# A change to a kernel

A Trainium2 kernel in Tile. Each change is traced through the code before it is run; then its result is given, and at the end why.

## The inputs

From the reference program:

~~~python
kernel_name = 'mk_adj_resnorm_d4_adj_64_5ca39a'
~~~

The reference program's inputs, by name, type and shape:

~~~text
x: float32 [8, 2048, 64]
adj: float32 [2048, 2048]
L0_gnn_embedding: float32 [2048, 16]
L0_gnn_weight: float32 [16, 3, 64, 64]
L0_gnn_bias: float32 [16, 64]
L1_gnn_H: float32 [2048, 64]
L1_gnn_W: float32 [64, 64]
L1_gnn_W_ind: float32 [64, 64]
L1_gnn_a_node: float32 [64]
L1_gnn_a_gn: float32 [64]
L1_gnn_a_ge: float32 [64]
L1_gnn_fcW: float32 [64, 128]
L1_gnn_fcb: float32 [128]
L1_gnn_av: float32 [128]
L2_gnn_weight_self: float32 [64, 64]
L2_gnn_weight_neighbor: float32 [64, 64]
L2_gnn_bias: float32 [64]
L3_gnn_W: float32 [64, 64]
~~~

## The kernel

This version passes the check below. Parts that the changes do not touch are left out, as marked.

~~~python
from contextlib import ExitStack, contextmanager
import concourse.bass as bass
from concourse import mybir
import concourse.tile as tile
from concourse.masks import make_identity
from concourse._compat import with_exitstack
F32 = mybir.dt.float32
F32R = mybir.dt.float32r
AF = mybir.ActivationFunctionType
ALU = mybir.AluOpType
AX = mybir.AxisListType
PSUM = bass.MemoryType.PSUM
DRAM = bass.MemoryType.DRAM
B, N, C, E, D, K, J = 8, 2048, 64, 64, 16, 3, 128
P = 128
NT = N // P
NQ, QW = 4, 512
NP = B // 2
BC = B * C
# ... lines 20 to 33 left out
def r_(ap):
    return ap.bitcast(F32R)
@with_exitstack
def kernel_body(
# ... lines 38 to 41 left out
    at: bass.AP,
# ... lines 43 to 61 left out
):
    nc = tc.nc
    const = ctx.enter_context(tc.tile_pool(name="const", bufs=1))
    ident = const.tile([P, P], F32, tag="ident", name="ident")
    make_identity(nc, ident)
    ones = const.tile([P, P], F32, tag="ones", name="ones")
    nc.vector.memset(ones, 1.0)
# ... lines 69 to 72 left out
    cols_of = {
        k: const.tile([P, NT], F32, tag=k, name=k)
        for k in ("s1", "s2", "sdeg", "dinv", "dinv2", "sdinv")
# ... lines 76 to 86 left out
    def layernorm(ln, r, dst, name, swap=False, mhalf=None):
# ... lines 88 to 94 left out
        nc.scalar.activation(sq, r, AF.Square, scale=C ** -0.5)
# ... lines 96 to 98 left out
        if mhalf is not None:
# ... lines 100 to 116 left out
    def transpose(dst, src):
        nc.tensor.matmul(dst, src, ident, start=True, stop=True, is_transpose=True)
# ... lines 119 to 128 left out
    def poly_sum(ps_p, srcs, w_sb, emb_sb, j, ncols, r3):
        for bq in range(2):
            for dq in range(4):
                pp = ps_p.tile([P, 2, 2, 4 * C], F32, tag="pp", name=f"pp_{j}_{bq}_{dq}")
                for pl in range(2):
                    for k, src in enumerate(srcs):
                        for h in range(2):
                            rs = slice(h * 64, (h + 1) * 64)
# ... lines 137 to 152 left out
    def program_order():
        traced = nc.cur_bb.bb.instructions
        before = traced[-1]
        yield
        start = next(k for k in reversed(range(len(traced))) if traced[k] is before) + 1
        last = {}
        for ins in traced[start:]:
            if ins.engine in (
                mybir.EngineType.PE, mybir.EngineType.DVE, mybir.EngineType.Activation,
                mybir.EngineType.Pool,
            ):
                if ins.engine in last:
                    tc.add_manual_dep(
                        ins, last[ins.engine].name,
                        mybir.DependencyInfo(
                            mybir.DependencyClass.NoSync, mybir.DependencyReason.DATA
                        ),
                        reason="program_order",
                    )
                last[ins.engine] = ins
# ... lines 173 to 181 left out
    def lists_flag(box, tot, pm, w, an, avc):
# ... lines 183 to 185 left out
        part = box[:, NT:2 * NT + E + 3]
        nc.vector.memset(part, 0.0)
        nc.vector.tensor_scalar(part[:, 0:NT], cnt, -3.0, 0.0, op0=ALU.add, op1=ALU.max)
        yield
        nc.vector.tensor_reduce(
            part[:, NT:NT + E], pm.rearrange("p t e -> p e t"), AX.X, ALU.add
# ... lines 192 to 194 left out
        nc.vector.tensor_reduce(part[:, NT + E:NT + E + 1], cnt, AX.X, ALU.add)
        nc.vector.scalar_tensor_tensor(
            part[:, NT + E + 1:NT + E + 2], avc, -1.0, avc, op0=ALU.mult, op1=ALU.max
        )
        yield
        sq = part[0:C, NT + E + 2:NT + E + 3]
        prod = box[0:C, 108:108 + C]
        nc.vector.tensor_tensor(prod, w[0:C], an[0:C], ALU.mult)
        nc.vector.tensor_reduce(sq, prod, AX.X, ALU.add)
        nc.vector.tensor_tensor(sq, sq, sq, ALU.mult)
        yield
        tot = tot()[:, 0:NT + E + 3]
        nc.tensor.matmul(tot, ones, part, start=True, stop=True)
        good = box[:, 172:172 + NT + E + 3]
        for lo, hi, bound, op in (
            (0, NT, 128.5, ALU.is_lt),
            (NT, NT + E, 0.5, ALU.is_gt),
            (NT + E, NT + E + 1, 0.5, ALU.is_lt),
            (NT + E + 1, NT + E + 2, 40.0, ALU.is_lt),
            (NT + E + 2, NT + E + 3, 25.0, ALU.is_lt),
        ):
            nc.vector.tensor_scalar(good[:, lo:hi], tot[:, lo:hi], bound, None, op0=op)
        yield
        nc.vector.tensor_reduce(fine, good, AX.X, ALU.min)
    scr = ctx.enter_context(tc.tile_pool(name="scr", bufs=1, space=DRAM))
    masks = [scr.tile([P, NT, P], F32, tag=f"m{j}", name=f"mask_{j}") for j in range(NT)]
    kept = [scr.tile([P, BC], F32, tag=f"k{j}", name=f"kept_{j}") for j in range(NT)]
    s_row = scr.tile([1, N], F32, tag="s_row", name="s_row")
    lists = {
        k: [scr.tile(shape, F32, tag=f"{k}{q}", name=f"{k}_{q}") for q in range(NQ)]
        for k, shape in (
            ("oh01", [P, QW]), ("oh23", [P, QW]), ("S", [P, 4, P]), ("pT", [E, QW])
        )
    }
    kept_i = [
        [scr.tile([P, BC], F32, tag=f"i{j}_{k}", name=f"kept_i_{j}_{k}") for k in range(2)]
        for j in range(NT - 3)
    ]
    def memberships(pre, ps, pm, fcw_sb, fcb_sb, fcg_sb):
        nc.sync.dma_start(pm, hyp.rearrange("(t p) e -> p t e", p=P))
        order01 = pre.tile([P, 1], F32, tag="order01", name="order01")
        nc.vector.memset(order01[0:64], 1.0)
        nc.vector.memset(order01[64:128], 2.0)
        tri = pre.tile([E, 2, E], F32, tag="tri", name="tri")
        for h in range(2):
            nc.gpsimd.affine_select(
                out=r_(tri[:, h, :]), in_=ones[0:E, 0:E], compare_op=ALU.is_ge, fill=0.0,
                base=0, pattern=[[1, E]], channel_multiplier=-1,
            )
        ltri = pre.tile([P, P], F32, tag="ltri", name="ltri")
        nc.gpsimd.affine_select(
            out=ltri, in_=ones, compare_op=ALU.is_gt, fill=0.0, base=0,
            pattern=[[1, P]], channel_multiplier=-1,
        )
        iota = pre.tile([P, 2, P], F32, tag="iota", name="iota")
        nc.gpsimd.iota(
            iota[:, 0, :], pattern=[[1, P]], base=0, channel_multiplier=0,
            allow_small_or_imprecise_dtypes=True,
        )
        nc.gpsimd.tensor_scalar(iota[:, 1, :], iota[:, 0, :], 4.0, None, op0=ALU.add)
        cnt3, base3, end3 = (
            pre.tile([P, NT], F32, tag=k, name=k) for k in ("cnt3", "base3", "end3")
        )
        yield
        nc.vector.tensor_scalar(pm, pm, 0.0, None, op0=ALU.is_gt)
        yield
# ... lines 261 to 267 stand in the diff
        )
        yield
        nc.vector.tensor_copy(base3, pb[:, 0:NT])
        nc.vector.tensor_tensor(end3, base3, cnt3, ALU.add)
        nc.vector.tensor_tensor(fcg_sb, fcb_sb, pb[:, NT:NT + 1], ALU.subtract)
        for q in range(NQ):
            raw = pre.tile([P, QW], F32, tag="pT_raw", name=f"pT_raw_{q}")
            for h in range(2):
                nc.sync.dma_start(raw[h * 64:(h + 1) * 64], hypt[:, q * QW:(q + 1) * QW])
            pT = pre.tile([P, QW], F32, tag="pT", name=f"pT_{q}")
# ... lines 278 to 284 stand in the diff
            yield
            pfm = raw
            nc.vector.tensor_tensor(pfm, pf, pT, ALU.mult)
            oh01 = pre.tile([P, QW], F32, tag="oh01", name=f"oh01_{q}")
            nc.vector.tensor_scalar(r_(oh01), pfm, order01, None, op0=ALU.is_equal)
            nc.sync.dma_start(lists["oh01"][q], oh01)
            oh23 = pre.tile([P, QW], F32, tag="oh23", name=f"oh23_{q}")
            nc.vector.tensor_scalar(r_(oh23[0:64]), pfm[0:64], 3.0, None, op0=ALU.is_equal)
            S = pre.tile([P, 4, P], F32, tag="S", name=f"S_{q}")
            yield
# ... lines 295 to 301 stand in the diff
                nc.vector.tensor_scalar(
                    r_(S[:, t, :]), iota[:, 0, :], base3[:, j:j + 1], None, op0=ALU.is_ge
                )
                nc.vector.scalar_tensor_tensor(
                    r_(S[:, t, :]), iota[:, 0, :], end3[:, j:j + 1], S[:, t, :],
                    op0=ALU.is_lt, op1=ALU.mult,
                )
                yield
                rk = pre.tile([P, 2, E], F32, tag="rk", name=f"rk_{j}")
                for h in range(2):
                    nc.vector.scalar_tensor_tensor(
                        r_(rk[:, h, :]), sm[:, 0:E], base3[:, j:j + 1], pm[:, j, :],
                        op0=ALU.add, op1=ALU.mult,
                    )
                yield
                nc.tensor.matmul(
                    sm[:, P:2 * P], r_(rk.rearrange("p h e -> p (h e)")), r_(S[:, t, :]),
                    start=True, stop=True,
                )
                yield
                nc.vector.tensor_tensor(
                    r_(oh23[64:128, cols]), sm[64:128, P:2 * P], iota[64:128, 1, :], ALU.is_equal
                )
            nc.sync.dma_start(lists["oh23"][q], oh23)
            nc.sync.dma_start(lists["S"][q], S)
            yield
# ... lines 328 to 334 stand in the diff
                raw = rawp.tile([P, 2, QW], F32, tag="raw", name=f"xraw_{g}_{h}")
                lo = g * QW + h * 2 * P
                nc.sync.dma_start(
                    raw, xn[lo:lo + 2 * P, :].rearrange("(t p) c -> p t c", p=P)
                )
                for t in range(2):
                    j = 4 * g + 2 * h + t
                    nc.scalar.copy(r_(x_hi[:, j, :]), raw[:, t, :])
                    nc.vector.tensor_tensor(
# ... lines 344 to 391 stand in the diff
                            nc.tensor.matmul(
                                sp[:, jj:jj + 1], sb[0:1, j * P:(j + 1) * P], ones[0:1, 0:1],
# ... lines 394 to 409 stand in the diff
    def layer1(
        stack, own, wts, fcw_sb, fcb_sb, av_sb, fcg_sb, vecs, pm, es, hgr, aggp, agg_st, h_sb,
        i_hi, i_lo, mask_tile, times_mask,
    ):
        l1 = stack.enter_context(tc.tile_pool(name="fl1", bufs=1))
        minus1 = l1.tile([P, 1], F32, tag="minus1", name="minus1")
        nc.vector.memset(minus1, -1.0)
        mhalf = l1.tile([P, B], F32, tag="mhalf", name="mhalf")
        nc.vector.memset(mhalf, -0.5)
        oh01 = l1.tile([P, N], F32, tag="oh01", name="oh01")
        oh23 = l1.tile([P, N], F32, tag="oh23", name="oh23")
        S = l1.tile([P, NT, P], F32, tag="S", name="S")
        agg_hi, agg_lo = (
            l1.tile([P, BC], F32, tag=f"agg{i}", name=f"agg_{i}") for i in range(2)
        )
        ext = l1.tile([P, 2, 2, B], F32, tag="ext", name="ext")
        with tc.tile_pool(name="fa", bufs=2) as fa:
            pT = fa.tile([E, N], F32, tag="pT", name="pT", bufs=1)
            for q in range(NQ):
                cols = slice(q * QW, (q + 1) * QW)
                nc.sync.dma_start(pT[:, cols], lists["pT"][q])
                nc.sync.dma_start(oh01[:, cols], lists["oh01"][q])
                nc.sync.dma_start(S[:, 4 * q:4 * q + 4, :], lists["S"][q])
                nc.sync.dma_start(oh23[:, cols], lists["oh23"][q])
            stage1 = ExitStack()
            ps_tr, ps_mm = (
                stage1.enter_context(tc.tile_pool(name=n, bufs=k, space=PSUM))
                for n, k in (("ftr", 1), ("fmm", 1))
            )
            with program_order():
                md = fa.tile([P, NT, 2, E], F32, tag="md", name="md", bufs=1)
                for q in range(NQ):
                    t = slice(4 * q, 4 * q + 4)
                    nc.gpsimd.tensor_copy(
                        md[:, t], pm[:, t].unsqueeze(2).to_broadcast([P, 4, 2, E])
                    )
                denp = ps_tr.tile([P, B], F32, tag="den", name="denp")
                for j in range(NT):
                    nc.tensor.matmul(
                        denp, md[:, j].rearrange("p h e -> p (h e)"), es[:, j, :],
                        start=j == 0, stop=j == NT - 1,
                    )
                rden = fa.tile([P, B], F32, tag="rden", name="rdene", bufs=1)
                nc.vector.tensor_scalar(rden, denp, TINY, None, op0=ALU.max)
                nc.vector.reciprocal(rden, rden)
                agg = fa.tile([P, BC], F32, tag="hs", name="agg", bufs=3)
                nc.vector.tensor_tensor(b_view(agg), b_view(aggp), bcast(rden), ALU.mult)
                he = fa.tile([P, BC], F32, tag="xT", name="he")
                nc.scalar.activation(he, agg, AF.Exp)
                nagg_hi, nagg_lo = (
                    own.tile([P, BC], F32, tag=f"b0_{k}", name=f"nagg_{k}") for k in (11, 15)
                )
                def halves(hi, lo, f, c):
                    s = slice(0 if c else 64, P)
                    nc.vector.tensor_scalar(r_(hi[s]), agg[s], f, c, op0=ALU.mult, op1=ALU.add)
                    full = fa.tile([P, BC], F32, tag="full", name="full", bufs=1)
                    nc.vector.tensor_scalar(full[s], agg[s], f, c, op0=ALU.mult, op1=ALU.add)
                    nc.vector.tensor_tensor(r_(lo[s]), full[s], hi[s], ALU.subtract)
                nc.vector.tensor_scalar(he, he, 1.0, -1.0, op0=ALU.min, op1=ALU.add)
                nc.vector.tensor_tensor(he, he, agg, ALU.max)
                tr = ps_tr.tile([P, NP, P], F32, tag="tr", name="trhe")
                for pr in range(NP):
                    transpose(tr[:, pr, :], he[:, pr * P:(pr + 1) * P])
                heT = fa.tile([P, NP * P], F32, tag="hs", name="heT", bufs=3)
                nc.scalar.copy(heT, tr.rearrange("p r c -> p (r c)"))
                halves(agg_hi, agg_lo, 1.0, 1.0)
                fc = ps_mm.tile([P, 2, QW], F32, tag="mm", name="fche")
                for h in range(2):
                    rs = slice(h * 64, (h + 1) * 64)
# ... lines 479 to 486 left out
                sp = ps_tr.tile([P, QW], F32, tag="sm", name="sep")
                for b in range(B):
                    nc.tensor.matmul(
                        sp[:, b:b + 1], th[:, b % 2, (b // 2) * P:(b // 2 + 1) * P], av_sb,
# ... lines 491 to 493 left out
                nc.vector.tensor_scalar(ese, sp[:, 0:B], TOP, None, op0=ALU.min)
# ... lines 495 to 497 left out
                nc.vector.tensor_copy(r_(ese2[:, 0, :]), ese)
                nc.vector.tensor_tensor(r_(ese2[:, 1, :]), ese, ese2[:, 0, :], ALU.subtract)
                dn = ps_tr.tile([P, NT, 2, B], F32, tag="tr", name="dnp")
                for j in range(NT):
                    nc.tensor.matmul(
                        dn[:, j].rearrange("p k b -> p (k b)"), r_(pT[0:E, j * P:(j + 1) * P]),
                        r_(ese2[0:E].rearrange("p k b -> p (k b)")), start=True, stop=True,
                    )
                for h in range(2):
                    s = slice(h * 64, (h + 1) * 64)
# ... lines 508 to 530 left out
        ps_g = stack.enter_context(tc.tile_pool(name="fg", bufs=1, space=PSUM))
        ps_m = stack.enter_context(tc.tile_pool(name="fm", bufs=2, space=PSUM))
        ps_s = stack.enter_context(tc.tile_pool(name="fs", bufs=1, space=PSUM))
        ps_acc = stack.enter_context(tc.tile_pool(name="fi", bufs=1, space=PSUM))
        ps_fc = stack.enter_context(tc.tile_pool(name="ff", bufs=1, space=PSUM))
        extv = ext.rearrange("p u k b -> p (u k b)")
        def units(j, dst):
            cols = slice(j * P, (j + 1) * P)
            sm = ps_s.tile([P, QW], F32, tag="sm", name=f"sx_{j}")
            for i in range(2):
                nc.tensor.matmul(
                    sm[:, P + 32 * i:P + 32 * i + 32], (oh01, oh23)[i][:, cols], extv,
                    start=True, stop=True,
                )
            nc.tensor.matmul(
                sm[:, P + 64:P + 80], S[:, j, :], hgr[:, j].rearrange("p k b -> p (k b)"),
                start=True, stop=True,
            )
            transpose(sm[:, 0:P], S[:, j, :])
            yield "sx"
            ST = small("ST", f"ST_{j}", (P, P), 3)
            nc.scalar.copy(ST, sm[:, 0:P])
            ex = small("ex", f"ex_{j}", (P, 5, 2, B))
            nc.scalar.copy(ex.rearrange("p u k b -> p (u k b)"), sm[:, P:P + 80])
# ... lines 555 to 565 left out
            nc.scalar.activation(tau, gate, AF.Tanh, scale=0.5)
            tau3 = small("tau3", f"tau3_{j}")
            nc.scalar.activation(tau3, tau[:, 3, :], AF.Copy, bias=1.0)
# ... lines 569 to 577 left out
            for i in range(2):
                gp = ps_g.tile([P, 2, BC], F32, tag="g", name=f"gp_{j}_{i}")
                for u in range(2):
                    rs = slice(u * 64, (u + 1) * 64)
                    for part in (agg_hi, agg_lo):
                        nc.tensor.matmul(
                            gp[:, u, :], r_((oh01, oh23)[i][rs, cols]), r_(part[rs]),
                            start=part is agg_hi, stop=part is agg_lo,
# ... lines 586 to 592 left out
                nc.vector.scalar_tensor_tensor(
                    d[:, 0:n], h_sb[:, j, :].unsqueeze(1).to_broadcast([P, n, BC]), 1.0,
                    gp[:, 0:n], op0=ALU.add, op1=ALU.subtract,
# ... lines 596 to 604 left out
                if i == 0:
                    dp = ps_m.tile([P, BC], F32, tag="m", name=f"dp_{j}")
                    nc.tensor.matmul(dp, S[:, j, :], h_sb[:, j, :], start=True, stop=False)
                    for part in (nagg_hi, nagg_lo):
                        nc.tensor.matmul(
                            dp, r_(oh23[64:128, cols]), r_(part[64:128]),
                            start=False, stop=part is nagg_lo,
                        )
                    yield "dp"
                    for b in range(B):
                        bc = slice(b * C, (b + 1) * C)
                        nc.scalar.activation(
                            d2[:, 1, bc], dp[:, bc], AF.Copy, scale=tau3[:, b:b + 1]
# ... lines 618 to 636 left out
        def industry(j):
            a = mask_tile(mjp, j, "l1")
            acc = ps_acc.tile([P, BC], F32, tag="acc", name=f"ind_{j}")
            for mt in range(NT):
                times_mask(acc, a, i_hi, i_lo, mt)
                if mt % 2 == 1:
                    yield "i"
            sdeg = cols_of["sdeg"][:, j:j + 1]
            ind = row("ind", f"ind_{j}")
            nc.scalar.activation(ind, acc, AF.Copy, scale=sdeg)
# ... lines 647 to 649 left out
            nc.vector.scalar_tensor_tensor(
                dlt, acc, sdeg, g_of[j], op0=ALU.mult, op1=ALU.subtract
# ... lines 652 to 654 left out
        def mix_and_norm(j):
# ... lines 656 to 663 left out
            for i, src in enumerate((g, ind)):
                mv = ps_m.tile([P, BC], F32, tag="m", name=f"trm_{j}_{i}")
                for pr in range(NP):
                    pc = slice(pr * P, (pr + 1) * P)
# ... lines 668 to 676 left out
                for h in range(2):
                    rs = slice(h * 64, (h + 1) * 64)
# ... lines 679 to 683 left out
            nc.vector.tensor_tensor(th, fc, th, ALU.subtract)
            yield "sub"
            df = ps_s.tile([P, QW], F32, tag="sm", name=f"df_{j}")[:, 0:B]
# ... lines 687 to 693 left out
            nc.scalar.activation(sw, df, AF.Tanh, scale=0.5)
# ... lines 695 to 709 left out
            nc.scalar.activation(sq, r, AF.Square, scale=C ** -0.5)
# ... lines 711 to 718 left out
            for b in range(B):
                bc = slice(b * C, (b + 1) * C)
                nc.scalar.activation(x2[:, j, bc], r[:, bc], AF.Copy, scale=rstd[:, b:b + 1])
# ... lines 722 to 734 left out
        def run(who, j, whats):
            for what in whats.split():
                if 0 <= j < NT:
                    got = next(who[j])
                    assert got == what, (j, got, what)
        with program_order():
# ... lines 741 to 751 left out
    def layer0(
        own, l0s, rawp, mskp, ps_acc, ps_tr, ps_p, w_sb, emb_sb, bias_sb, bad, deg, y_hi, y_lo,
        layer1s,
    ):
# ... lines 756 to 761 left out
        def tile(tag, name, shape=(P, BC), bufs=2):
            if tag not in homes:
                return l0s.tile(list(shape), F32, tag=tag, name=name, bufs=bufs)
            turn[tag] = turn.get(tag, -1) + 1
            home = homes[tag][turn[tag] % len(homes[tag])]
            return own.tile(list(shape), F32, tag=f"b0_{home}", name=name)
        def load_adj(j):
            raws[j] = []
            for h in range(2):
                raw = rawp.tile([P, 8, P], F32, tag="raw", name=f"adj_{j}_{h}")
                for k in range(2):
                    nc.sync.dma_start(
                        raw[:, 4 * k:4 * k + 4, :],
                        at[j // 4, 2 * h + k][:, :, (j % 4) * P:(j % 4 + 1) * P],
                    )
                raws[j].append(raw)
            srow[j] = tile("srow", f"srow_{j}", (P, P), 3)
            nc.sync.dma_start(srow[j], s_row[0, j * P:(j + 1) * P].partition_broadcast(P))
        def load_x(j):
            ncols = slice(j * P, (j + 1) * P)
# ... lines 782 to 788 left out
        def mask(j, h):
            m = mskp.tile([P, 8, P], F32, tag="m", name=f"msk_{j}_{h}")
            nc.vector.tensor_scalar(r_(m), raws[j][h], 0.0, None, op0=ALU.is_gt)
# ... lines 792 to 812 left out
        def first_terms(j):
            y1 = tile("y1", f"y1_{j}")
            nc.gpsimd.tensor_tensor(y1, y_hi[:, j, :], y_lo[:, j, :], ALU.add)
# ... lines 816 to 835 left out
        def product(j):
            acc = ps_acc.tile([P, BC], F32, tag="acc", name=f"y2p_{j}")
            for mt in range(NT):
                for part in (y_hi, y_lo):
                    nc.tensor.matmul(
                        acc, r_(msk[j, mt // 8][:, mt % 8, :]), r_(part[:, mt, :]),
                        start=mt == 0 and part is y_hi, stop=mt == NT - 1 and part is y_lo,
                    )
                if mt == NT - 1:
                    y2 = tile("y2", f"y2_{j}")
                    nc.scalar.activation(y2, acc, AF.Copy, scale=cols_of["s2"][:, j:j + 1])
                    terms[j]["y2n"] = y2
                yield
        def second_term(j):
# ... lines 850 to 854 left out
            nc.vector.tensor_tensor(y2T, tr, terms[j]["x"], ALU.subtract)
            terms[j]["y2"] = y2T
        def degrees(j):
            dp = ps_tr.tile([P, QW], F32, tag="tr", name=f"dgp_{j}")
            nc.tensor.matmul(
                dp[:, 0:1], msk[j, 1, "s"][1][:, 0], ones[:, 0:1], start=True, stop=True
            )
            nc.scalar.copy(deg[:, j:j + 1], dp[:, 0:1])
        def weigh(j, g):
# ... lines 864 to 866 left out
            for pl in range(2):
                for k, name in enumerate(("x", "y1", "y2")):
                    for h in range(2):
                        rs = slice(h * 64, (h + 1) * 64)
# ... lines 871 to 884 left out
        def normed(j, step):
            r = resid[j]
            if step == 0:
# ... lines 888 to 893 left out
                nc.scalar.activation(sq, r, AF.Square, scale=C ** -0.5)
# ... lines 895 to 921 left out
        def scores(j):
            sp = ps_tr.tile([P, NP, 2, 2], F32, tag="tr", name=f"sgp_{j}")
            for pr in range(NP):
                nc.tensor.matmul(
                    sp[:, pr].rearrange("p i h -> p (i h)"), xTs[j][:, pr, :],
# ... lines 927 to 929 left out
            nc.scalar.copy(sg, sp[:, :, 0, :])
            nc.scalar.copy(hgr[:, j, 0, :].rearrange("p (r h) -> p r h", h=2), sp[:, :, 1, :])
# ... lines 932 to 937 left out
        def project(j):
            mm = ps_p.tile([P, 2, 2, 4 * C], F32, tag="pp", name=f"hp_{j}")
            mm = mm.rearrange("p h l (m x) -> p h (l m) x", m=2)
            for pr in range(NP):
                for h in range(2):
                    rs = slice(h * 64, (h + 1) * 64)
# ... lines 944 to 952 left out
            if stay:
                hi, lo = y_hi[:, j, :], y_lo[:, j, :]
# ... lines 955 to 957 left out
            nc.scalar.copy(r_(by_half(hi)), mm[:, :, :, C:2 * C])
            nc.vector.tensor_tensor(
                r_(by_half(lo)), mm[:, :, :, C:2 * C], by_half(hi), ALU.subtract
# ... lines 961 to 985 left out
        with program_order():
# ... lines 987 to 989 left out
            for _ in product(0):
                pass
            second_term(0)
            for j in range(NT + 1):
# ... lines 994 to 997 left out
                for g in range(8):
# ... lines 999 to 1013 left out
                    elif g == 3:
                        if j + 1 < NT:
                            for _ in product(j + 1):
                                pass
# ... lines 1018 to 1020 left out
                        if j == NT - 2:
                            for t in range(len(kept_i)):
                                for y, kept_part in zip((y_hi, y_lo), kept_i[t]):
# ... lines 1024 to 1026 left out
                    elif g == 5:
                        when(j + 1, compare, 1)
                        if j:
                            next(flags, None)
# ... lines 1031 to 1038 left out
    def short_program(top):
# ... lines 1040 to 1053 left out
        def load_weights():
            for h in range(2):
                s = slice(h * 64, (h + 1) * 64)
                nc.sync.dma_start(wb[s, 0:C], w1)
                nc.sync.dma_start(wb[s, C:2 * C], w1i)
            for i, v in enumerate((a_node, a_gn, a_ge)):
# ... lines 1060 to 1067 left out
            for h in range(2):
                s = slice(h * 64, (h + 1) * 64)
# ... lines 1070 to 1072 left out
        def prepare(ps, pre):
# ... lines 1074 to 1076 left out
            yield from memberships(pre, ps, pm, fcw_sb, fcb_sb, fcg_sb)
        big = top.enter_context(tc.tile_pool(name="big", bufs=1))
        y_hi, y_lo = buffer(big, 0, "y_hi"), buffer(big, 1, "y_lo")
# ... lines 1080 to 1083 left out
        def times_mask(acc, a, hi, lo, mt):
            for part in (hi, lo):
                nc.tensor.matmul(
                    acc, r_(a[:, mt, :]), r_(part[:, mt, :]),
                    start=mt == 0 and part is hi, stop=mt == NT - 1 and part is lo,
# ... lines 1089 to 1093 left out
        with tc.tile_pool(name="l0", bufs=1) as l0, tc.tile_pool(
            name="raw", bufs=4
        ) as rawp, tc.tile_pool(name="msk", bufs=4) as mskp:
            bad = l0.tile([P, 2 * NT], F32, tag="bad", name="bad")
            deg = l0.tile([P, NT], F32, tag="deg", name="deg")
            with tc.tile_pool(name="pre", bufs=1) as pre:
                first_product(
                    own, pre, rawp, mskp, y_hi, y_lo, lambda ps: prepare(ps, pre)
# ... lines 1102 to 1105 left out
            aggp = agg_st.enter_context(tc.tile_pool(name="fag", bufs=1, space=PSUM)).tile(
                [P, BC], F32, tag="agg", name="aggp"
            )
            with tc.tile_pool(name="l0s", bufs=2) as l0s, tc.tile_pool(
                name="accs0", bufs=1, space=PSUM
            ) as ps_acc, tc.tile_pool(name="trs0", bufs=2, space=PSUM) as ps_tr, tc.tile_pool(
                name="pps0", bufs=2, space=PSUM
            ) as ps_p:
                layer0(
                    own, l0s, rawp, mskp, ps_acc, ps_tr, ps_p, w_sb, emb_sb, bias_sb, bad, deg,
                    y_hi, y_lo, (h_sb, wb, wa, vecs, av_sb, pm, es, hgr, aggp),
                )
                s1, dinv = cols_of["s1"], cols_of["dinv"]
                nc.vector.tensor_tensor(deg, deg, s1, ALU.mult)
                nc.vector.tensor_scalar(deg, deg, 0.0, None, op0=ALU.max)
                nc.scalar.activation(dinv, deg, AF.Sqrt, bias=ones[:, 0:1])
                nc.vector.reciprocal(dinv, dinv)
                nc.vector.tensor_tensor(cols_of["dinv2"], dinv, dinv, ALU.mult)
                nc.vector.tensor_tensor(cols_of["sdinv"], s1, dinv, ALU.mult)
                nc.vector.tensor_scalar(deg, deg, 1.0, None, op0=ALU.max)
                nc.vector.reciprocal(deg, deg)
                nc.vector.tensor_tensor(cols_of["sdeg"], s1, deg, ALU.mult)
                nc.vector.tensor_reduce(bad[:, 0:1], bad, AX.X, ALU.add)
                sp = ps_tr.tile([P, QW], F32, tag="tr", name="badp")
                nc.tensor.matmul(sp[:, 0:1], ones, bad[:, 0:1], start=True, stop=True)
                nc.vector.tensor_scalar(bad[:, 0:1], sp[:, 0:1], 0.5, None, op0=ALU.is_lt)
                nc.vector.tensor_tensor(bad[:, 0:1], bad[:, 0:1], fine, ALU.mult)
                nc.vector.tensor_scalar(flag, bad[:, 0:1], -1.0, 1.0, op0=ALU.mult, op1=ALU.add)
        x2 = layer1(
            own, wts, fcw_sb, fcb_sb, av_sb, fcg_sb, vecs, pm, es, hgr, aggp, agg_st, h_sb, y_hi,
            y_lo, mask_tile, times_mask,
        )
        with tc.tile_pool(name="l2", bufs=2) as l2p, tc.tile_pool(
            name="mj2", bufs=3
        ) as mjp, tc.tile_pool(name="ylo", bufs=1) as ylop, tc.tile_pool(
            name="acc2", bufs=2, space=PSUM
        ) as ps_acc, tc.tile_pool(name="tr2", bufs=2, space=PSUM) as ps_tr, tc.tile_pool(
            name="mm2", bufs=2, space=PSUM
        ) as ps_mm:
# ... lines 1145 to 1152 left out
            u_hi, u_lo = y_hi, y_lo
            for j in range(NT):
                xT = x_transposed(x2, j, f"l2_{j}")
                for p2 in range(2):
# ... lines 1157 to 1161 left out
                    cs = slice(p2 * 256, (p2 + 1) * 256)
                    def pair(t):
                        return t[:, j, cs].rearrange("p (i c) -> p i c", i=2)
                    nc.scalar.copy(r_(pair(u_hi)), mm[:, :, 1, :])
                    nc.vector.tensor_tensor(
                        r_(pair(u_lo)), mm[:, :, 1, :], pair(u_hi), ALU.subtract
# ... lines 1168 to 1178 left out
            def projected(j):
# ... lines 1180 to 1185 left out
                di = cols_of["dinv"][:, j:j + 1]
                nc.scalar.activation(r_(v_hi[:, j, :]), mm, AF.Copy, scale=di)
                nc.vector.scalar_tensor_tensor(
                    r_(v_lo[:, j, :]), mm, di, v_hi[:, j, :], op0=ALU.mult, op1=ALU.subtract
                )
                nc.vector.scalar_tensor_tensor(
                    x2[:, j, :], mm, cols_of["dinv2"][:, j:j + 1], x2[:, j, :],
                    op0=ALU.mult, op1=ALU.add,
                )
            for j in range(NT):
                a = mask_tile(mjp, j, "l2")
                acc = ps_acc.tile([P, BC], F32, tag="acc", name=f"a2_{j}")
                for mt in range(NT):
                    times_mask(acc, a, u_hi, u_lo, mt)
                r = l2p.tile([P, BC], F32, tag="r", name=f"r2_{j}")
                nc.vector.scalar_tensor_tensor(
                    r, acc, cols_of["s1"][:, j:j + 1], x2[:, j, :], op0=ALU.mult, op1=ALU.add
# ... lines 1203 to 1207 left out
            for j in range(NT):
                a = mask_tile(mjp, j, "l3")
                acc = ps_acc.tile([P, BC], F32, tag="acc", name=f"a3_{j}")
                for mt in range(NT):
                    times_mask(acc, a, v_hi, v_lo, mt)
                r = l2p.tile([P, BC], F32, tag="r", name=f"r3_{j}")
                nc.vector.scalar_tensor_tensor(
                    r, acc, cols_of["sdinv"][:, j:j + 1], x2[:, j, :], op0=ALU.mult, op1=ALU.add
# ... lines 1216 to 1219 left out
    def general_program(ctx):
# ... lines 1221 to 1235 left out
        def a_loader(pool):
            held = {}
            def piece(q, kk):
                if (q, kk) not in held:
                    if len(held) == AT_BUFS:
                        del held[next(iter(held))]
                    t = pool.tile([P, 4, QW], F32, tag="at", name=f"at_{q}_{kk}")
                    nc.sync.dma_start(t, at[q, kk])
                    held[q, kk] = t
                return held[q, kk]
            return piece
        def a_times(piece, q, jj, rhs, acc):
            for mt in range(NT):
                nc.tensor.matmul(
                    acc,
                    piece(q, mt // 4)[:, mt % 4, jj * P:(jj + 1) * P],
                    rhs[:, mt, :],
                    start=mt == 0,
                    stop=mt == NT - 1,
                )
        with tc.tile_pool(name="gl0", bufs=1) as l0, tc.tile_pool(
            name="gat0", bufs=AT_BUFS
        ) as at0, tc.tile_pool(name="gacc0", bufs=2, space=PSUM) as ps_acc, tc.tile_pool(
            name="gtr0", bufs=2, space=PSUM
        ) as ps_tr, tc.tile_pool(name="gpp0", bufs=2, space=PSUM) as ps_p:
# ... lines 1261 to 1263 left out
            for q in range(NQ):
                cols = slice(q * QW, (q + 1) * QW)
                for kk in range(4):
                    a = piece(q, kk)
                    for m in range(4):
                        if kk == 0 and m == 0:
# ... lines 1270 to 1272 left out
                for jj in range(4):
                    j = 4 * q + jj
                    acc = ps_acc.tile([P, BC], F32, tag="acc", name=f"y1p_{j}")
                    a_times(piece, q, jj, x_sb, acc)
                    nc.scalar.copy(y1[:, j, :], acc)
            degp = ps_tr.tile([P, QW], F32, tag="tr", name="degp")
            for j in range(NT):
                nc.tensor.matmul(
                    degp[:, j:j + 1], rows[:, j * P:(j + 1) * P], ones[:, 0:1], start=True, stop=True
                )
            nc.scalar.activation(dinv, degp[:, 0:NT], AF.Sqrt, bias=ones[:, 0:1])
            nc.vector.reciprocal(dinv, dinv)
            for q in reversed(range(NQ)):
                cols = slice(q * QW, (q + 1) * QW)
# ... lines 1287 to 1290 left out
                for pr in range(NP):
                    pc = slice(pr * P, (pr + 1) * P)
# ... lines 1293 to 1296 left out
                    acc = ps_acc.tile([P, QW], F32, tag="acc", name=f"y2p_{q}_{pr}")
                    for mt in range(NT):
                        nc.tensor.matmul(
                            acc,
                            y1[:, mt, pc],
                            piece(q, mt // 4)[:, mt % 4, :],
                            start=mt == 0,
                            stop=mt == NT - 1,
                        )
                    nc.vector.scalar_tensor_tensor(
                        y2T[:, pr, :], acc, 2.0, xT[:, pr, :], op0=ALU.mult, op1=ALU.subtract
                    )
                for jj in range(4):
                    j = 4 * q + jj
                    ncols = slice(jj * P, (jj + 1) * P)
# ... lines 1312 to 1335 left out
        def replicated(vec, name):
# ... lines 1337 to 1339 left out
            for h in range(2):
                s = slice(h * 64, (h + 1) * 64)
# ... lines 1342 to 1357 left out
        for h in range(2):
            s = slice(h * 64, (h + 1) * 64)
# ... lines 1360 to 1377 left out
        def member_cap(t):
            nc.vector.tensor_scalar(t, t, 0.0, BIG, op0=ALU.is_gt, op1=ALU.mult)
            nc.vector.tensor_scalar(t, t, NEG, None, op0=ALU.add)
        with tc.tile_pool(name="g_h", bufs=1) as hp:
# ... lines 1382 to 1388 left out
            with tc.tile_pool(name="g_l1b", bufs=1) as l1b, tc.tile_pool(
                name="g_l1s", bufs=2
            ) as l1s, tc.tile_pool(name="g_trb", bufs=2, space=PSUM) as ps_tr, tc.tile_pool(
                name="g_mmb", bufs=4, space=PSUM
            ) as ps_mm, tc.tile_pool(name="g_aggb", bufs=1, space=PSUM) as ps_agg:
# ... lines 1394 to 1397 left out
                for pr in range(NP):
                    pc = slice(pr * P, (pr + 1) * P)
                    xT = l1b.tile([P, N], F32, tag="xa", name=f"xT1_{pr}")
                    for q in range(NQ):
# ... lines 1402 to 1409 left out
                    for q in range(NQ):
                        cols = slice(q * QW, (q + 1) * QW)
# ... lines 1412 to 1427 left out
                    for q in range(NQ):
                        cols = slice(q * QW, (q + 1) * QW)
# ... lines 1430 to 1443 left out
                    for q in range(NQ):
# ... lines 1445 to 1454 left out
                    for h in range(2):
                        s = slice(h * 64, (h + 1) * 64)
# ... lines 1457 to 1471 left out
                    for q in range(NQ):
                        cols = slice(q * QW, (q + 1) * QW)
# ... lines 1474 to 1488 left out
            with tc.tile_pool(name="g_l1c", bufs=2) as l1c, tc.tile_pool(
                name="g_l1t", bufs=2
            ) as l1t, tc.tile_pool(name="g_l1z", bufs=2) as l1z, tc.tile_pool(
                name="g_trc", bufs=2, space=PSUM
            ) as ps_tr, tc.tile_pool(name="g_hb", bufs=2, space=PSUM) as ps_hb, tc.tile_pool(
                name="g_gp", bufs=1, space=PSUM
            ) as ps_g:
                def coefficients(pr):
# ... lines 1497 to 1507 left out
                    nc.vector.tensor_tensor(
                        l2b, l2b, mx.unsqueeze(2).to_broadcast([P, 2 * NT, E]), ALU.subtract
# ... lines 1510 to 1518 left out
                    for q in range(NQ):
# ... lines 1520 to 1527 left out
                def interpolate(pr, half, f):
# ... lines 1529 to 1539 left out
                    for c in range(HW // QW):
                        lo = half * HW + c * QW
                        nc.vector.scalar_tensor_tensor(
                            t[:, c * QW:(c + 1) * QW], hb[:, c * QW:(c + 1) * QW], af,
                            beta[:, pr, lo:lo + QW], op0=ALU.subtract, op1=ALU.mult,
# ... lines 1545 to 1563 left out
                steps = [(pr, half, f) for pr in range(NP) for half in range(2) for f in range(C)]
                coef = {0: coefficients(0)}
                ready = interpolate(*steps[0])
                for i, (pr, half, f) in enumerate(steps):
# ... lines 1568 to 1570 left out
                    if i + 1 < len(steps):
                        ready = interpolate(*steps[i + 1])
# ... lines 1573 to 1585 left out
        with tc.tile_pool(name="g_l1e", bufs=2) as l1e, tc.tile_pool(
            name="g_acce", bufs=2, space=PSUM
        ) as ps_acc, tc.tile_pool(name="g_fce", bufs=2, space=PSUM) as ps_fc, tc.tile_pool(
            name="g_dfe", bufs=2, space=PSUM
        ) as ps_df, tc.tile_pool(name="g_tre", bufs=2, space=PSUM) as ps_tr:
            for q in range(NQ):
                cols = slice(q * QW, (q + 1) * QW)
                dg = ps_df.tile([P, QW], F32, tag="df", name=f"dg_{q}")
                nc.tensor.matmul(dg, ones, rows[:, cols], start=True, stop=True)
                rdeg = l1e.tile([P, QW], F32, tag="rdeg", name=f"rdeg_{q}", bufs=1)
                nc.vector.tensor_scalar(rdeg, dg, 1.0, None, op0=ALU.max)
                nc.vector.reciprocal(rdeg, rdeg)
                mix = l1e.tile([P, NP, QW], F32, tag="mix", name=f"mix_{q}", bufs=1)
                for pr in range(NP):
                    acc = ps_acc.tile([P, QW], F32, tag="acc", name=f"ind_{q}_{pr}")
                    for mt in range(NT):
                        nc.tensor.matmul(
                            acc,
                            hind[:, mt, pr * P:(pr + 1) * P],
                            piece(q, mt // 4)[:, mt % 4, :],
                            start=mt == 0,
                            stop=mt == NT - 1,
                        )
                    ind = l1e.tile([P, QW], F32, tag="ind", name=f"indT_{q}_{pr}")
                    nc.vector.tensor_tensor(ind, acc, rdeg, ALU.mult)
                    g = gT[:, pr, cols]
                    df = ps_df.tile([P, QW], F32, tag="df", name=f"df_{q}_{pr}")
                    for n, (h, s) in enumerate((h, s) for h in range(2) for s in range(2)):
                        rs = slice(h * 64, (h + 1) * 64)
# ... lines 1615 to 1621 left out
                    nc.vector.tensor_tensor(ind, ind, g, ALU.subtract)
# ... lines 1623 to 1643 left out
        with tc.tile_pool(name="g_l2", bufs=1) as l2p, tc.tile_pool(
            name="g_acc2", bufs=2, space=PSUM
        ) as ps_acc, tc.tile_pool(name="g_tr2", bufs=2, space=PSUM) as ps_tr, tc.tile_pool(
            name="g_mm2", bufs=4, space=PSUM
        ) as ps_mm:
# ... lines 1649 to 1656 left out
            for j in reversed(range(NT)):
                xT = x_transposed(j, f"l2_{j}")
                us = ps_mm.tile([P, BC], F32, tag="mm", name=f"us_{j}")
                nc.tensor.matmul(
                    us, ones[0:1, :], bias2_sb.to_broadcast([1, B, C]), start=True, stop=False
# ... lines 1662 to 1674 left out
            for q in reversed(range(NQ)):
                for jj in range(4):
                    j = 4 * q + jj
                    acc = ps_acc.tile([P, BC], F32, tag="acc", name=f"a2_{j}")
                    a_times(piece, q, jj, u_sb, acc)
                    r = ln([P, BC], "r", f"r2_{j}")
                    nc.vector.tensor_tensor(r, acc, x_sb[:, j, :], ALU.add)
                    layernorm(ln, r, x_sb[:, j, :], f"l2_{j}")
            y_sb = buffer(l2b, 2, "y")
            for j in range(NT):
# ... lines 1685 to 1691 left out
                nc.scalar.activation(y_sb[:, j, :], yp, AF.Copy, scale=di)
# ... lines 1693 to 1695 left out
            for q in range(NQ):
                for jj in range(4):
                    j = 4 * q + jj
                    acc = ps_acc.tile([P, BC], F32, tag="acc", name=f"a3_{j}")
                    a_times(piece, q, jj, y_sb, acc)
                    r = ln([P, BC], "r", f"r3_{j}")
                    nc.vector.scalar_tensor_tensor(
                        r, acc, dinv[:, j:j + 1], x_sb[:, j, :], op0=ALU.mult, op1=ALU.add
# ... lines 1704 to 1716 left out
def kernel(**inputs):
# ... lines 1718 to 1723 left out
    laid = {
        "xn": x.transpose(1, 0, 2).reshape(N, BC),
        "xt": x.reshape(NP, 2, N, C).transpose(1, 3, 0, 2).reshape(P, NP, N),
        "at": adj.T.reshape(4, 4, P, NQ, QW).transpose(3, 0, 2, 1, 4),
# ... lines 1728 to 1758 left out
~~~

## The check

Each version is built for the chip and then run in the instruction-level simulator with its race detector on. The run must end, and the outputs must be finite and agree with the reference within bounds. A version can fail by a data race, a semaphore race, a deadlock, NaN or inf, wrong values, a read of memory that it has not written, or a refusal by the build. The simulator fills memory that was never written with NaN and refuses most reads of bytes that still belong to an earlier tile. Tile gives a tile its slot at its first write; tiles of one tag take their slots in the order in which the code first writes them, while other ready work may be reordered; a deadlock over slots is found when the kernel is built. The race detector takes semaphore waits and drains, with what follows from them, as order. Queue order serves between TensorE's matmuls and transposes, except in the row-tile case below; on another engine it does not order a compute instruction's write after an earlier compute instruction's read, whatever the distance. It also counts as data races, when nothing orders them, two engines on one PSUM bank and 32-partition quadrant, reads included; two matmuls from different row tiles of one tiling mode into one bank and quadrant; and two Pool instructions in which different Q7 cores both read or both write the same 16 partitions, the cores being counted from each operand's start partition. A wait on an engine's compute instruction covers its earlier compute instructions. Most reads of SBUF or PSUM bytes last written under another tensor's name are refused, padding included.

## Change 1, to the kernel above

~~~diff
--- before.py
+++ after.py
@@ -261,7 +261,7 @@
         nc.vector.tensor_reduce(cnt3, pm, AX.X, ALU.add)
         nc.vector.tensor_scalar(cnt3, cnt3, -3.0, 0.0, op0=ALU.add, op1=ALU.max)
         yield
-        pb = ps.tile([P, QW], F32, tag="sp", name="pb")
+        pb = ps.tile([P, QW], F32, tag="li", name="pb")
         nc.tensor.matmul(pb[:, 0:NT], ltri, cnt3, start=True, stop=True)
         nc.tensor.matmul(
             pb[:, NT:NT + 1], fcw_sb[0:C], ones[0:C, 0:1], start=True, stop=True
@@ -278,7 +278,7 @@
             nc.vector.tensor_scalar(r_(pT), raw, 0.0, None, op0=ALU.is_gt)
             nc.sync.dma_start(lists["pT"][q], pT[0:E])
             yield
-            pf = ps.tile([P, QW], F32, tag="sp", name=f"pf_{q}")
+            pf = ps.tile([P, QW], F32, tag="li", name=f"pf_{q}")
             nc.tensor.matmul(
                 pf, r_(tri.rearrange("p h e -> p (h e)")), r_(pT[0:E]), start=True, stop=True
             )
@@ -295,7 +295,7 @@
             for t in range(4):
                 j = 4 * q + t
                 cols = slice(t * P, (t + 1) * P)
-                sm = ps.tile([P, QW], F32, tag="sp", name=f"sm_{j}")
+                sm = ps.tile([P, QW], F32, tag="li", name=f"sm_{j}")
                 nc.tensor.matmul(
                     sm[:, 0:E], r_(pT[0:E, cols]), r_(tri[:, 0, :]), start=True, stop=True
                 )
@@ -328,7 +328,7 @@
     def first_product(own, pre, rawp, mskp, y_hi, y_lo, prepare):
         sb = pre.tile([P, N], F32, tag="sb", name="sb")
         x_hi, x_lo = buffer(own, 0, "x_hi"), buffer(own, 1, "x_lo")
-        with tc.tile_pool(name="acc0", bufs=7, space=PSUM) as ps_acc, tc.tile_pool(
+        with tc.tile_pool(name="acc0", bufs=6, space=PSUM) as ps_acc, tc.tile_pool(
             name="sm0", bufs=1, space=PSUM
         ) as ps_s:
             def split_x(g, h):
@@ -344,48 +344,65 @@
                         r_(x_lo[:, j, :]), raw[:, t, :], x_hi[:, j, :], ALU.subtract
                     )
             steps = prepare(ps_s)
-            for q in range(NQ):
-                qc = slice(q * QW, (q + 1) * QW)
-                accs = [
-                    ps_acc.tile([P, BC], F32, tag="acc", name=f"y1p_{4 * q + jj}")
-                    for jj in range(4)
-                ]
-                kks = [q] + [kk for kk in range(4) if kk != q]
-                dg = pre.tile([P, 4, P], F32, tag="dg", name=f"dg_{q}")
-                for i, kk in enumerate(kks):
-                    for h in range(2):
-                        raw = rawp.tile([P, 2, QW], F32, tag="raw", name=f"raw_{q}_{kk}_{h}")
-                        nc.sync.dma_start(raw, at[q, kk][:, 2 * h:2 * h + 2, :])
-                        if q == 0:
-                            split_x(kk, h)
-                        m = mskp.tile([P, 2, QW], F32, tag="m", name=f"m_{q}_{kk}_{h}")
-                        nc.vector.tensor_scalar(r_(m), raw, 0.0, None, op0=ALU.is_gt)
-                        if i == 0:
-                            for t in range(2):
-                                jj = 2 * h + t
-                                nc.vector.tensor_tensor(
-                                    dg[:, jj, :], raw[:, t, jj * P:(jj + 1) * P], ident, ALU.mult
+            pieces = [
+                (q, i, kk, h)
+                for q in range(NQ)
+                for i, kk in enumerate([q] + [kk for kk in range(4) if kk != q])
+                for h in range(2)
+            ]
+            m_of, dgs, accs = {}, {}, {}
+            def begin(n):
+                if n >= len(pieces):
+                    return
+                q, i, kk, h = pieces[n]
+                raw = rawp.tile([P, 2, QW], F32, tag="raw", name=f"raw_{q}_{kk}_{h}")
+                nc.sync.dma_start(raw, at[q, kk][:, 2 * h:2 * h + 2, :])
+                m = mskp.tile([P, 2, QW], F32, tag="m", name=f"m_{q}_{kk}_{h}")
+                nc.vector.tensor_scalar(r_(m), raw, 0.0, None, op0=ALU.is_gt)
+                m_of[n] = m
+                if q == 0:
+                    split_x(kk, h)
+                if i == 0:
+                    if h == 0:
+                        dgs[q] = pre.tile([P, 4, P], F32, tag="dg", name=f"dg_{q}")
+                    for t in range(2):
+                        jj = 2 * h + t
+                        nc.vector.tensor_tensor(
+                            dgs[q][:, jj, :], raw[:, t, jj * P:(jj + 1) * P], ident, ALU.mult
+                        )
+            with program_order():
+                begin(0)
+                begin(1)
+                for n, (q, i, kk, h) in enumerate(pieces):
+                    begin(n + 2)
+                    qc = slice(q * QW, (q + 1) * QW)
+                    if i + h == 0:
+                        accs[q] = [
+                            ps_acc.tile([P, BC], F32, tag="acc", name=f"y1p_{4 * q + jj}")
+                            for jj in range(4)
+                        ]
+                    m = m_of.pop(n)
+                    for t in range(2):
+                        mt = 4 * kk + 2 * h + t
+                        for jj in range(4):
+                            for part in (x_hi, x_lo):
+                                nc.tensor.matmul(
+                                    accs[q][jj],
+                                    r_(m[:, t, jj * P:(jj + 1) * P]),
+                                    r_(part[:, mt, :]),
+                                    start=i + h + t == 0 and part is x_hi,
+                                    stop=i == 3 and h + t == 2 and part is x_lo,
                                 )
-                        for t in range(2):
-                            mt = 4 * kk + 2 * h + t
-                            for jj in range(4):
-                                for part in (x_hi, x_lo):
-                                    nc.tensor.matmul(
-                                        accs[jj],
-                                        r_(m[:, t, jj * P:(jj + 1) * P]),
-                                        r_(part[:, mt, :]),
-                                        start=i + h + t == 0 and part is x_hi,
-                                        stop=i == 3 and h + t == 2 and part is x_lo,
-                                    )
-                        if q and (q, i) > (1, 0):
-                            for _ in range(4):
+                        if n > 9 and i:
+                            for _ in range(1 + t):
                                 next(steps, None)
-                    if i == 0:
+                    if (i, h) == (0, 1):
                         sp = ps_s.tile([P, QW], F32, tag="sp", name=f"sp_{q}")
                         nc.tensor.matmul(
-                            sp, ones, dg.rearrange("p j n -> p (j n)"), start=True, stop=True
+                            sp, ones, dgs[q].rearrange("p j n -> p (j n)"), start=True, stop=True
                         )
                         nc.scalar.copy(sb[:, qc], sp)
+                    if (i, h) == (1, 0):
                         sp = ps_s.tile([P, QW], F32, tag="sp", name=f"sc_{q}")
                         for jj in range(4):
                             j = 4 * q + jj
@@ -394,16 +411,16 @@
                                 start=True, stop=True,
                             )
                         nc.vector.tensor_copy(cols_of["s1"][:, 4 * q:4 * q + 4], sp[:, 0:4])
-                for jj in range(4):
-                    j = 4 * q + jj
-                    s = cols_of["s1"][:, j:j + 1]
-                    nc.scalar.activation(r_(y_hi[:, j, :]), accs[jj], AF.Copy, scale=s)
-                    nc.vector.scalar_tensor_tensor(
-                        r_(y_lo[:, j, :]), accs[jj], s, y_hi[:, j, :],
-                        op0=ALU.mult, op1=ALU.subtract,
-                    )
-            for _ in steps:
-                pass
+                    if (i, h) == (3, 1):
+                        for jj in range(4):
+                            j = 4 * q + jj
+                            s = cols_of["s1"][:, j:j + 1]
+                            nc.scalar.activation(r_(y_hi[:, j, :]), accs[q][jj], AF.Copy, scale=s)
+                            nc.vector.scalar_tensor_tensor(
+                                r_(y_lo[:, j, :]), accs[q][jj], s, y_hi[:, j, :],
+                                op0=ALU.mult, op1=ALU.subtract,
+                            )
+                assert next(steps, None) is None
             nc.sync.dma_start(s_row, sb[0:1, :])
             nc.vector.tensor_scalar(cols_of["s2"], cols_of["s1"], 2.0, None, op0=ALU.mult)
     @with_exitstack
~~~

### Trace

**Step 1. The hunks in order.**
- Hunks at 261, 278 and 295: `pb`, `pf_q` and `sm_j` move from tag `"sp"` to tag `"li"` in pool `ps`, which is `sm0` (`bufs=1`).
- Hunk at 328: `acc0` goes from `bufs=7` to `bufs=6`.
- Hunk at 344, first part: a list `pieces` and a function `begin(n)` hold the loads, masks, `split_x` and `dg`. The whole loop sits inside `program_order()`.
- Same hunk, lower part: matmuls read `m_of.pop(n)`. The generator is advanced by `if n > 9 and i: for _ in range(1 + t)`.
- `sp_q` is made at `(i, h) == (0, 1)` and `sc_q` at `(1, 0)`.
- Last hunk: the evacuation moves to `(3, 1)`. The loop `for _ in steps: pass` goes, and `assert next(steps, None) is None` takes its place.

**Step 2. PSUM banks.** Every tile here is `[P, 512]` F32, 2 KiB, one bank. `acc0` takes 6, and `sm0` takes one for `"sp"` and one for `"li"`. The sum is 8, which is the number of banks per partition, so the space fits as far as the printed pools go.

**Step 3. Accumulator slots.** With 6 slots and 4 tiles per q, does q = 1 block? Its tiles are first written at n = 8. The tiles of q = 0 are read for the last time under `(i, h) == (3, 1)` at n = 7, earlier in program order. Tiles 4 and 5 take the two spare slots; tiles 6 and 7 need `accs[0][0]` and `accs[0][1]`, whose readers stand earlier in the code. No cycle arises. The start flag is set once per tile, at `i + h + t == 0 and part is x_hi`, and each tile owns its bank.

**Step 4. Masks and raws.** `mskp` has 4 slots. Before the loop `begin(0)` and `begin(1)` run; at n = 0 `begin(2)` runs. Live masks are n, n+1 and n+2, three of four. At n = 30 and n = 31, `begin(32)` and `begin(33)` return at once because `len(pieces)` is 32. Every `m_of.pop(n)` finds its entry.

In `rawp`, `raw_n` is followed by `xraw` for q = 0, both under tag `"raw"`. The `dg` multiply reads `raw_n` after one more `"raw"` tile has been made, with 4 slots available. That holds.

**Step 5. The x parts.** Do the matmuls of q = 0 find x? `split_x(kk, h)` writes chunks `j = 4*kk + 2*h + t`. The matmul reads `mt = 4 * kk + 2 * h + t`, the same index, and `begin(n)` precedes it by two pieces. Later q reuse all 16 chunks, already written by `begin(7)`.

**Step 6. `dg` and the row sums.** `dgs[q]` halves are written in `begin(8q)` and `begin(8q+1)`. The matmul into `sp_q` stands at n = 8q+1, after both. The next `dg`, in one slot, is first written in `begin(8q+8)`, reached at n = 8q+6. Its predecessor was read at 8q+1, so the slot is free. `sb[:, qc]` is written by ACT before the `sc_q` matmuls of n = 8q+2 read it, and `s1` is written before the evacuation of n = 8q+7. These close.

**Step 7. The generator: how many advances?** The condition `if n > 9 and i` sits inside `for t in range(2)`. A piece gives `1 + 0` calls for t = 0 and `1 + 1` for t = 1, so 3 calls.

Pieces with n > 9 are 10..31, which is 22. Those with i = 0 among them are 16, 17, 24 and 25. That leaves 18 pieces: 10..15, 18..23 and 26..31. The calls come to 18 × 3 = 54, and the one in the `assert` makes 55.

**Step 8. How many yields does the generator hold?** Four stand before the q loop of `memberships`: after the allocations, after the `pm` compare, after `cnt3`, and after the `pb` matmuls.

Inside one q there is one after the `lists["pT"]` DMA, one after the `pf` matmul and one after `S = pre.tile(...)`. Each of the four t then gives three: after the `S` product, after `rk`, and after the second `sm` matmul. One more comes after the `lists["S"]` DMA. That is 3 + 12 + 1 = 16 per q, 64 for four.

The total is 68 yields, so 69 calls would be needed to reach the end. Lines 1074 to 1076 of `prepare` are left out; any yield there only raises the number.

The former code made 22 × 4 = 88 calls and then drained the rest with `for _ in steps`, so it did not depend on the count.

**Step 9. Does the assert stop the build?** Each `yield` is bare, and `yield from memberships(...)` passes the value on. So `next(steps, None)` gives `None` whether the generator is exhausted or merely paused. The condition is true in both cases. The assert cannot catch the shortfall.

**Step 10. Where does the generator stop?** Yields 1 to 4 are the preamble. Yields 5 to 52 are q = 0, 1 and 2 (48). Call 53 runs to the yield after the `pT_3` store, and call 54 to the yield after the `pf_3` matmul. Call 55 (the assert) writes `oh01_3`, stores `lists["oh01"][3]`, writes `oh23[0:64]`, and pauses after making the `S_3` tile.

Never traced are the sixteen steps for j = 12 to 15 and the lines `nc.sync.dma_start(lists["oh23"][q], oh23)` and `nc.sync.dma_start(lists["S"][q], S)` for q = 3. `steps` is local to `first_product`, and no later printed line advances it.

**Step 11. Who reads those bytes?** `layer1` loops `for q in range(NQ)` and issues `nc.sync.dma_start(S[:, 4 * q:4 * q + 4, :], lists["S"][q])` and `nc.sync.dma_start(oh23[:, cols], lists["oh23"][q])`. At q = 3 both sources are DRAM tiles of `scr` that no printed instruction writes. `lists` is defined once, and the only printed stores into it stand in `memberships`. The tiles `S` and `oh23` then feed `units(j)` for j = 12..15.

So the loads read memory never written. NaN in matmuls would be a consequence, met later than the read itself.

**Step 12. Remaining places.** Could the forced order deadlock with the single `"li"` slot? `pb`, `pf_q` and `sm_j` are each read by DVE before the code writes the next one, and all slot releases point to earlier instructions, so no cycle shows. Two engines on one bank: the ACT and DVE reads of `accs[q][jj]` are within one tile, where Tile serialises them. `matmul` operands such as `r_(m[...])` keep their earlier forms. None of these precedes the finding.

**Step 13. Weighing.** The slot, bank and order checks close. The advance count does not: 55 calls against 68 printed yields, with an assert that is true either way. The gap is fixed at trace time and holds on every schedule. The expected first failure is the read of `lists["S"][3]` or `lists["oh23"][3]`, never written. A build refusal of that same read, or NaN noticed first, is less likely.

Verdict before the run: it reads memory that it has not written, or goes out of bounds (chance of passing: 4 in 100).

### Result

The version produced NaN or inf.

~~~text
NonfiniteError: S_3_121 has 65536 nan elements, 100%
~~~

## Trying a fix

Step 10 found the fault. `S_3_121` is the never-stored `lists["S"][3]`: 128 × 4 × 128 is 65536, all NaN. The advance count and vacuous assert leave it unfinished. A repair must finish `steps` inside the pools; `range(2)` keeps the interleaving, and a drain covers left-out yields.

~~~diff
--- before.py
+++ after.py
@@ -395,5 +395,5 @@
                                 )
                         if n > 9 and i:
-                            for _ in range(1 + t):
+                            for _ in range(2):
                                 next(steps, None)
                     if (i, h) == (0, 1):
@@ -421,5 +421,6 @@
                                 op0=ALU.mult, op1=ALU.subtract,
                             )
-                assert next(steps, None) is None
+                for _ in steps:
+                    pass
             nc.sync.dma_start(s_row, sb[0:1, :])
             nc.vector.tensor_scalar(cols_of["s2"], cols_of["s1"], 2.0, None, op0=ALU.mult)
~~~

Eighteen pieces now give 18 × 4 = 72 calls, against 69 for the printed yields, and the drain finishes any remainder before the pools close. Both `lists["S"][3]` and `lists["oh23"][3]` are then stored. PSUM stays at eight banks and each `"li"` slot waits only on earlier code. The newly traced steps for j = 12 to 15 repeat the pattern of earlier ones, so the remaining risk is a second fault hidden by the NaN. Chance of passing: 88 in 100.

The patched version passed the check.

The run confirms that finishing `steps` clears the failure (the patched version was not run on a chip). The patch cures the fault and adds no forced order beyond the change's own. It gives up the assert, which tested nothing, and part of the sparser pacing. Neither hunk was run alone: on the printed yields either would end the generator, and the drain also covers yields in left-out lines.

## Why change 1 failed

A paused generator emits nothing further, and a bare `yield` makes `next(steps, None)` return the same `None` as exhaustion. The rule comes from the code. Before the change, 22 × 4 = 88 calls and then `for _ in steps: pass` protected the last stores. A chip would load whatever bytes lay there: harm by the code, not run.

The trace in hindsight. The forecast of a failure and its cause were right; the kind named in the verdict, a read of unwritten memory, was not the kind reported. Steps 7 to 11 decided it. One false ranking stands in step 13, that NaN noticed first "is less likely": NaN is what the message reports. The NaN was reported in the list itself: the on-chip tile made as `S_3` bears the same name, but this version neither writes nor reads it. Step 10 miscounts: three yields for each of j = 12 to 15 make twelve steps, not sixteen; sixteen is the count of yields in a whole q. Step 8 leaned on left-out lines 1074 to 1076, which could only raise the yield count; step 2 rested on the printed pools. The message names only one list, but `lists["oh23"][3]` was unstored too, and the patched version stores both.

To carry over. When a change paces a generator that emits instructions by a fixed number of `next` calls, drain it at the end or count the calls against its yields, and check that any end test distinguishes a bare `yield` from exhaustion.
